# A change to a kernel

A Trainium2 kernel in raw Bass. Each change is traced through the code before it is run; then its result is given, and at the end why.

## The inputs

From the reference program:

~~~python
kernel_name = 'mk_adaln_attn_ffn_d1_seqx_r4_bd2cd5'
~~~

The reference program's inputs, by name, type and shape:

~~~text
x: float32 [16, 256, 256]
itok_B_0_8: int32 [16]
itok_B_0_15: int32 [16]
L0_cond_W1: float32 [10, 256, 64]
L0_cond_b1: float32 [10, 64]
L0_cond_W2: float32 [10, 64, 256]
L0_cond_b2: float32 [10, 256]
L0_cond_gamma: float32 [10, 256]
L0_cond_beta: float32 [10, 256]
L0_attn_segment_pos: int32 [2, 512]
L0_attn_Wq: float32 [256, 256]
L0_attn_Wk: float32 [16, 256]
L0_attn_Wv: float32 [16, 256]
L0_attn_Wf: float32 [256, 256]
L0_attn_bf: float32 [256]
L0_cond2_fc1_w: float32 [1024, 256]
L0_cond2_fc1_b: float32 [1024]
L0_cond2_fc2_w: float32 [192, 1024]
L0_cond2_fc2_b: float32 [192]
L0_cond2_experts_w: float32 [16, 64, 1024]
L0_cond2_experts_b: float32 [16, 64]
L0_ffn_w1_w: float32 [1024, 256]
L0_ffn_w1_s: float32 [1024]
L0_ffn_w2_w: float32 [1024, 256]
L0_ffn_w2_s: float32 [1024]
L0_ffn_h1_w: float32 [1024, 1024]
L0_ffn_h1_s: float32 [1024]
L0_ffn_h2_w: float32 [1024, 1024]
L0_ffn_h2_s: float32 [1024]
L0_ffn_w3_w: float32 [256, 1024]
L0_ffn_w3_s: float32 [256]
~~~

## The kernel

This version passes the check below. Parts that the changes do not touch are left out, as marked.

~~~python
from contextlib import ExitStack
import numpy as np
import concourse.bass as bass
from concourse import mybir
F32 = mybir.dt.float32
F32R = mybir.dt.float32r
BF16 = mybir.dt.bfloat16
I32 = mybir.dt.int32
U16 = mybir.dt.uint16
ALU = mybir.AluOpType
ACT = mybir.ActivationFunctionType
AX = mybir.AxisListType
P = 128
B, T, D = 16, 256, 256
KD = D // P
NT = T // P
TOK = B * T
L, A = 10, 64
NH, HD = 16, 16
NP = NH // 2
SLOT = 64
MAX_ROW = 3 * HD
SLOTS = 3
V_ROWS = ((MAX_ROW + 2, 14), (SLOT + MAX_ROW + 2, 2))
HID = 1024
KH = HID // P
# ... lines 27 to 30 left out
HEAD = 1
# ... lines 32 to 49 left out
OP_RING = 3
# ... lines 51 to 65 left out
FIRST_BANKS = (4, 5, 6, 7, 4, 5, 0, 1)
# ... lines 67 to 72 left out
def build(nc, x_t, x_tok, lang, expert, cond_w1, cond_w2, cond_vec, w_q, w_kv, w_f, b_f, ident_d, mask_d, key_row_d,
          fc1_w, fc1_b, fc2_w, fc2_b, exp_w, exp_b, ffn_d, hid_d, ffn_s, out_t):
    ctx = ExitStack()
    with ctx:
        def sb(name, shape, dt=F32, where=ctx):
            return where.enter_context(nc.sbuf_tensor(name, shape, dt))
        def sem(name):
            return ctx.enter_context(nc.semaphore(name))
        banks = [ctx.enter_context(nc.psum_tensor(f"bank{i}", [P, 512], F32)) for i in range(8)]
        ring, side, max_bank, score_bank = banks[0:2], banks[2:4], banks[4:6], banks[6:8]
# ... lines 83 to 107 left out
        for name in """
                sp_settled pool_settled dve_settled raw_loaded const_loaded ffn_copied ffn_loaded const_made ident_made row_made
                front_loaded hidden_mm hidden_out adapted_mm u_out norm_t_mm norm_t_out q_mm q_hi q_low q_moved kv_mm keys_hi keys_out kv_out v_t_mm values_out
# ... lines 111 to 117 stand in the diff
                comb_made comb_checked comb_stored low_step bits_max bits_summed flag_ready
                yc_loaded yc_hi yc_split resid2_loaded sil_ready prod_ready in_mm h_mm w3_part out_mm
# ... lines 120 to 128 left out
        one = ExitStack()
        fc1_raw = sb("fc1_raw", [P, KD, HID], F32, one)
        xt = sb("xt", [P, KD, T], F32, one)
        xtok = sb("xtok", [P, NT, D], F32, one)
        w1c = sb("w1c", [P, KD, P], F32, one)
        w2c = sb("w2c", [A + 1, D], F32, one)
        vec = sb("vec", [P, 5], F32, one)
        wq = sb("wq", [P, KD, D], F32, one)
        wkv = sb("wkv", [P, KD, P], F32, one)
        h_t = sb("h_t", [A + 1, T], F32, one)
        u = sb("u", [P, NT, D], F32, one)
        stats = sb("stats", [P, NT, 6], F32, one)
        moments = sb("moments", [P, NT, 2], F32, one)
        veps = sb("veps", [P, NT], F32, one)
        half = sb("half", [P, NT], F32, one)
        rstd = sb("rstd", [P, NT], F32, one)
        norm = sb("norm", [P, NT, D], F32, one)
# ... lines 146 to 154 left out
        neg_max = sb("neg_max", [P, NT, NP, 2], F32, one)
        m2 = sb("m2", [P, NT, 2, 2, NP], F32, one)
# ... lines 157 to 164 left out
        wf = sb("wf", [P, KD, D], F32, one)
        bf = sb("bf", [P, KD], F32, one)
# ... lines 167 to 174 stand in the diff
        comb = [sb("comb0", [P, 8, HALF], F32, one), comb1]
        one.close()
# ... lines 177 to 204 left out
        def is_first(n):
            return isinstance(n, int) and n == 0
        def all_iterations(eng, iteration):
            iteration(-1, 2, True, True, False, False)
            iteration(0, 0, True, True, True, False)
            with eng.Fori(0, (B - 4) // SLOTS) as third:
                for step in (1, 2, 3):
                    iteration(SLOTS * third + step, step % SLOTS, True, True, True, True)
# ... lines 213 to 215 left out
        def settle(eng, name):
            eng.sem_inc(s[name], 1)
# ... lines 218 to 223 stand in the diff
                sp.dma_start(xt[:, :, :], x_t[:, :, bass.ds(n * T, T)]).then_inc(s["front_loaded"], 16)
                if is_first(n):
# ... lines 226 to 231 stand in the diff
                    settle(sp, "sp_settled")
                sp.dma_start(xtok[:, :, :], x_tok[bass.ds(n, 1)].rearrange("a p t d -> p (a t) d")).then_inc(s["front_loaded"], 16)
                sp.dma_start(vec[:, :], cond_vec[bass.ds(l, 1)].rearrange("a p c -> p (a c)")).then_inc(s["front_loaded"], 16)
            def load_resid(b):
# ... lines 236 to 241 stand in the diff
                for i, part in enumerate((q_high, q_rest, q_high)):
                    for par in range(2):
                        row = SLOT * par + HD * i
                        sp.dma_start(q_t[slot][row:row + HD, :, :].bitcast(F32), part[:, par, :].bitcast(F32)).then_inc(s["q_moved"], 16)
            def move_maxima(n, slot):
                sp.wait_ge(s["max_t_out"], n + 1)
                settle(sp, "sp_settled")
# ... lines 249 to 252 left out
            def store_x1(b):
                sp.wait_ge(s["x1_out"], HEAD + KD * (b + 1))
                sp.dma_start(x1_scratch[:, :, bass.ds(b * T, T)], x1[:, :, :]).then_inc(s["x1_stored"], 16)
# ... lines 256 to 297 left out
            sp.dma_start(ident[:, :], ident_d).then_inc(s["const_loaded"], 16)
            sp.dma_start(wq[:, :, :], w_q).then_inc(s["const_loaded"], 16)
            sp.dma_start(wkv[:, :, :], w_kv).then_inc(s["const_loaded"], 16)
            sp.dma_start(wf[:, :, :], w_f).then_inc(s["const_loaded"], 16)
            sp.dma_start(bf[:, :], b_f).then_inc(s["const_loaded"], 16)
# ... lines 303 to 309 left out
            load_front(1)
            sp.wait_ge(s["const_made"], 1)
            move_queries(0, 0)
            load_front(2)
            sp.wait_ge(s["const_made"], 3)
            move_queries(1, 1)
            move_maxima(0, 0)
            load_front(3)
# ... lines 318 to 321 left out
                sp.dma_start(comb[c][:, A21, :], hid_d[c, :, 3, :]).then_inc(comb_loaded[c % 2], 16)
            store_ffn()
# ... lines 324 to 330 stand in the diff
                    move_maxima(b + 1, (step + 1) % SLOTS)
# ... lines 332 to 337 stand in the diff
            move_maxima(B - 2, (B - 2) % SLOTS)
            sp.wait_ge(s["fc1_split"], KD)
            sp.dma_start(fc2_raw[:, :, :], fc2_w).then_inc(s["fc2_loaded"], 16)
# ... lines 341 to 346 stand in the diff
            ids = expert_ids(0)
            sp.wait_ge(s["adapted_mm"], B)
# ... lines 349 to 361 stand in the diff
                load_x(t + 1)
                ids = expert_ids(t + 1)
# ... lines 364 to 393 left out
        def _(pool):
            for name in HEAD_STARTED:
                pool.sem_inc(s[name], HEAD)
            nc.gpsimd.memset(q_t[0][:, :, :].bitcast(F32), 0.0).then_inc(s["const_made"], 1)
# ... lines 398 to 407 stand in the diff
            nc.gpsimd.tensor_copy(ident_b[:, :], ident[:, :]).then_inc(s["ident_made"], 1)
            def rstd_of(n):
                pool.wait_ge(s["veps_ready"], n + 1)
                if is_first(n):
                    pool.wait_ge(s["const_made"], 2)
                nc.gpsimd.tensor_tensor(rstd[:, :], veps[:, :], half[:, :], ALU.pow).then_inc(s["rstd_ready"], 1)
            def causal(b, f):
                pool.wait_ge(s["exp_done"], UNITS * b + 2 * f + 2)
                settle(pool, "pool_settled")
# ... lines 417 to 421 left out
            def iteration(b, slot, front, maxima, softmax, tail):
                last_front, last_maxima = front and isinstance(b, int) and b == B - 3, maxima and not front
                if softmax:
                    causal(b, 0)
                    causal(b, 1)
                if front:
# ... lines 428 to 430 left out
                elif last_maxima:
                    combine(0, 3)
                if softmax:
# ... lines 434 to 480 left out
        def _(act):
            def hidden(n):
                act.wait_ge(s["hidden_mm"], n + 1)
                nc.scalar.activation(h_t[0:A, :], side[0][0:A, 0:T], ACT.Relu, bias=vec[0:A, 4:5]).then_inc(s["hidden_out"], 1)
            def affine(n):
                act.wait_ge(s["norm_t_mm"], n + 1)
                for k in range(KD):
                    last = nc.scalar.activation(norm_t[:, k, :], side[0][:, k * T:(k + 1) * T], ACT.Identity,
                                                bias=vec[:, 2 + k:3 + k], scale=vec[:, k:k + 1])
                last.then_inc(s["norm_t_out"], 1)
            def queries_high(n):
                act.wait_ge(s["q_mm"], n + 1)
                if not is_first(n):
                    act.wait_ge(s["q_moved"], 96 * n)
                nc.scalar.activation(q_high[:, :, :], ring[0][:, :].rearrange("p (a t) -> p a t", a=2), ACT.Copy, scale=QSCALE).then_inc(s["q_hi"], 1)
            def keys_high(n, slot):
                act.wait_ge(s["kv_mm"], n + 1)
                nc.scalar.activation(kv[:, :], ring[1][:, 0:T], ACT.Copy).then_inc(s["kv_out"], 1)
# ... lines 499 to 502 left out
            def exponential(b, u):
                act.wait_ge(s["score_mm"], UNITS * b + u + 1)
                f, par = u // 2, u % 2
                first = score_fill(f)[0]
# ... lines 507 to 519 stand in the diff
                    act.wait_ge(s["maxima_moved"], 64 * n)
                nc.scalar.activation(m_t[:, :], max_bank[1][0:4 * NP, 0:T], ACT.Copy).then_inc(s["max_t_out"], 1)
            def iteration(b, slot, front, maxima, softmax, tail):
                if front:
                    hidden(b + 2)
                if tail:
                    products_out(b - 1, False)
                    products_out(b - 1, True)
                if softmax and not maxima:
                    act.wait_ge(s["maxima_moved"], 64 * B)
                    store_chunk(0)
                if softmax:
                    for u in range(0, 6):
                        exponential(b, u)
                if front:
# ... lines 535 to 543 stand in the diff
                if softmax:
                    exponential(b, 8)
                if front:
                    keys_high(b + 2, (slot + 2) % SLOTS)
                if softmax:
# ... lines 549 to 551 left out
                if maxima:
                    maxima_out(b + 1)
                if maxima and not front:
# ... lines 555 to 568 left out
            def check_chunk(c):
# ... lines 570 to 574 left out
                nc.scalar.activation(junk[:, :], low_halves(comb[c % 2][:, 0:STORED, :].rearrange("p s c -> p (s c)")), ACT.Copy,
                                     accum_out=low_sums[:, c:c + 1]).then_inc(s["comb_checked"], 1)
            def check_piece(t):
                act.wait_ge(s["comb_checked"], t + 2)
                nc.scalar.activation(junk[:, 0:PIECE], low_halves(ffn_w[:, t * PIECE:(t + 1) * PIECE]), ACT.Copy,
# ... lines 580 to 588 left out
            def cond2_tile(t):
                for m in range(KH):
                    if t == 0 and m == 0:
# ... lines 592 to 599 stand in the diff
                    if m >= 2:
                        act.wait_ge(s["act_ready"], HEAD + KH * t + m - 1)
                    elif t:
                        act.wait_ge(s["act_ready"], HEAD + KH * t)
                    bank = banks[m % 6 if t else FIRST_BANKS[m]]
                    nc.scalar.activation(g_raw[:, m % 2, :], bank[:, :], ACT.Gelu, bias=fc1_bias[:, m:m + 1]).then_inc(s["raw_ready"], 1)
# ... lines 606 to 612 left out
            act.wait_ge(s["raw_ready"], KH * TILES)
            act.sem_inc(s["phase2_over"], 1)
            act.wait_ge(s["phase2_over"], 4)
            def high(pair, o, k):
# ... lines 617 to 622 left out
                elif pair:
# ... lines 624 to 649 left out
                nc.scalar.activation(op_hi[:, o % OP_RING, k], x_blk[:, operand_home(o), k], ACT.Copy).then_inc(s["op_hi"], 1)
            def y_high(t):
                act.wait_ge(s["yc_loaded"], 16 * (t + 1))
                act.wait_ge(s["in_mm"], 2 * KH * (t - 1))
                nc.scalar.activation(yc_hi[:, t % 2], yc[:, :, :], ACT.Copy).then_inc(s["yc_hi"], 1)
# ... lines 655 to 660 left out
            def hidden_layer(pair, layer):
                run, at, o = 2 * pair + layer, HOMES[layer], PRODUCTS * layer
                sc = (SC_H1, SC_H2)[layer]
                def first_product(m):
                    act.wait_ge(s["h_mm"], KB * (PRODUCTS * run + P1) + m + 1)
                    act.wait_ge(s["c12_ready"], HEAD + KB * run)
                    nc.scalar.activation(u2[:, m, :], banks[m][:, :], ACT.Copy).then_inc(s["p1_out"], 1)
# ... lines 668 to 718 left out
        def _(dve):
            def add_adapted(n):
                dve.wait_ge(s["adapted_mm"], n + 1)
                nc.vector.tensor_tensor(u[:, :, :], side[1][:, :].rearrange("p (t d) -> p t d", t=NT), xtok[:, :, :], ALU.add).then_inc(s["u_out"], 1)
                dve.wait_ge(s["u_out"], n + 1)
                for t in range(NT):
                    nc.vector.bn_stats(stats[:, t, :], u[:, t, :]).then_inc(s["stats_ready"], 1)
                dve.wait_ge(s["stats_ready"], NT * (n + 1))
                settle(dve, "dve_settled")
                for t in range(NT):
                    nc.vector.bn_aggr(moments[:, t, :], stats[:, t, :]).then_inc(s["moments_ready"], 1)
                dve.wait_ge(s["moments_ready"], NT * (n + 1))
                nc.vector.tensor_scalar(veps[:, :], moments[:, :, 1], EPS, None, ALU.add).then_inc(s["veps_ready"], 1)
            def normalise(n):
                dve.wait_ge(s["rstd_ready"], n + 1)
                for t in range(NT):
                    nc.vector.tensor_scalar(norm[:, t, :], u[:, t, :], moments[:, t, 0:1], rstd[:, t:t + 1],
                                            ALU.subtract, ALU.mult).then_inc(s["norm_ready"], 1)
            def keys_low(n, slot):
                dve.wait_ge(s["keys_hi"], 2 * (n + 1))
                for par, rows in enumerate((slice(32, 64), slice(96, 128))):
                    nc.vector.tensor_tensor(keys[slot][rows, par, :], kv[rows, :], keys[slot][rows, par, :].bitcast(F32),
                                            ALU.subtract).then_inc(s["keys_out"], 1)
            def queries_low(n):
                dve.wait_ge(s["q_hi"], n + 1)
                nc.vector.scalar_tensor_tensor(out=q_rest[:, :, :], in0=ring[0][:, :].rearrange("p (a t) -> p a t", a=2), scalar=QSCALE,
                                               in1=q_high[:, :, :].bitcast(F32), op0=ALU.mult, op1=ALU.subtract).then_inc(s["q_low"], 1)
# ... lines 746 to 752 stand in the diff
                    at += rows
            def maximum(n, u):
                dve.wait_ge(s["max_mm"], UNITS * n + u + 1)
                t, first, pairs = max_unit(u)
                nc.vector.tensor_reduce(neg_max[:, t, first:first + pairs, :].rearrange("p c a -> p (c a)"),
                                        max_bank[u % 2][:, :].rearrange("p (c k) -> p c k", c=2 * pairs),
                                        AX.X, ALU.max, negate=True).then_inc(s["max_out"], 1)
# ... lines 760 to 764 left out
            def split_maxima(b):
                dve.wait_ge(s["max_out"], UNITS * (b + 1))
                nm = neg_max[:, :, :, :].rearrange("p t c a -> p t a c")
# ... lines 768 to 786 stand in the diff
                    split_fc1(b + 1)
                if maxima:
                    maximum(b + 1, 0)
                    maximum(b + 1, 1)
                if front:
                    add_adapted(b + 2)
                elif maxima:
                    split_x(0)
                else:
                    split_fc2b()
                    split_fc2a()
# ... lines 798 to 823 stand in the diff
                    split_maxima(b + 1)
                if front:
                    values_of(b + 2, (slot + 2) % SLOTS)
                if tail:
                    add_residual(b - 1)
# ... lines 829 to 841 left out
            def split_x(t):
                dve.wait_ge(s["xa_loaded"], 16 * (t + 1))
                if not is_first(t):
# ... lines 845 to 852 left out
            normalise(0)
            queries_low(0)
            keys_low(0, 0)
# ... lines 856 to 871 left out
            def cond2_tile(t, more):
                if not more:
                    fold_low()
                for m in range(KH):
                    dve.wait_ge(s["raw_ready"], KH * t + m + 1)
# ... lines 877 to 887 stand in the diff
                    dve.wait_ge(s["bits_summed"], 1)
# ... lines 889 to 891 left out
                if not is_first(t):
# ... lines 893 to 895 left out
                dve.wait_ge(s["unit_mm"], HEAD + (KH + KD) * t + KH + 2)
# ... lines 897 to 902 stand in the diff
            dve.wait_ge(s["y_ready"], HEAD + 3 * TILES)
# ... lines 904 to 910 left out
            def gated(pair, half, m):
# ... lines 912 to 915 left out
                nc.vector.scalar_tensor_tensor(out=x_blk[:, block, m % KB], in0=banks[(2 * m + 1) % 8][:, :], scalar=SC_W2[:, m:m + 1],
                                               in1=sil[:, m % 2, :], op0=ALU.mult, op1=ALU.mult).then_inc(s["prod_ready"], 1)
# ... lines 918 to 966 left out
            for pair in range(PAIRS):
# ... lines 968 to 984 left out
                for half in range(2):
                    if pair or half:
                        dve.wait_ge(s["out_stored"], HEAD + 16 * (2 * pair + half))
                    for m in range(KD):
                        dve.wait_ge(s["out_mm"], KD * (2 * pair + half) + m + 1)
                        nc.vector.scalar_tensor_tensor(out=outs[:, m, :], in0=banks[4 + 2 * half + m][:, :], scalar=SC_W3[:, m:m + 1], in1=resid2[:, half, m, :],
                                                       op0=ALU.mult, op1=ALU.add).then_inc(s["out_ready"], 1)
        @block.tensor
        def _(pe):
            mm = nc.tensor.matmul
            def adapter_in(n, tail):
# ... lines 996 to 1003 stand in the diff
            def adapter_out(n, tail):
                pe.wait_ge(s["hidden_out"], n + 1)
# ... lines 1006 to 1019 stand in the diff
                last.then_inc(s["norm_t_mm"], 1)
            def project_queries(n, tail):
                pe.wait_ge(s["norm_t_out"], n + 1)
                if tail:
                    pe.wait_ge(s["late_out"], n - 2)
                elif not is_first(n):
                    pe.wait_ge(s["q_low"], n)
                for m in range(KD):
                    for k in range(KD):
                        last = mm(ring[0][:, m * T:(m + 1) * T], wq[:, k, m * P:(m + 1) * P], norm_t[:, k, :], start=k == 0, stop=k == KD - 1)
                last.then_inc(s["q_mm"], 1)
            def project_keys(n, tail):
                if tail:
                    pe.wait_ge(s["early_out"], n - 2)
                elif not is_first(n):
                    pe.wait_ge(s["keys_out"], 2 * n)
                    pe.wait_ge(s["values_out"], 2 * n)
                for k in range(KD):
                    last = mm(ring[1][:, 0:T], wkv[:, k, :], norm_t[:, k, :], start=k == 0, stop=k == KD - 1)
                last.then_inc(s["kv_mm"], 1)
            def values_transposed(n):
                pe.wait_ge(s["kv_out"], n + 1)
                for t in range(NT):
                    last = nc.tensor.transpose(ring[1][:, T + t * P:T + (t + 1) * P], kv[:, t * P:(t + 1) * P], ident[:, :])
                last.then_inc(s["v_t_mm"], 1)
            def max_scores(n, slot, u):
                t, first, pairs = max_unit(u)
                dst = max_bank[u % 2]
                if u == 0:
                    pe.wait_ge(s["q_moved"], 96 * (n + 1))
                    pe.wait_ge(s["keys_out"], 2 * (n + 1))
                    if not is_first(n):
                        pe.wait_ge(s["max_out"], UNITS * n)
                elif u == 1 and not is_first(n):
                    pe.wait_ge(s["max_t_out"], n)
                elif u >= 2:
                    pe.wait_ge(s["max_out"], UNITS * n + u - 1)
                seen = P * (t + 1)
                for c in range(pairs):
                    mm(dst[:, 2 * c * seen:2 * (c + 1) * seen].rearrange("p (a k) -> p a k", a=2), q_t[slot][:, first + c, t * P:(t + 1) * P],
                       keys[slot][:, :, 0:seen], start=c == 0, stop=False)
                diag = dst[:, :].rearrange("p (h k) -> p h k", k=seen)[:, :, seen - P:seen]
                mm(diag, ident_b[:, :], mask[:, 0:2 * pairs, :], start=False, stop=True).then_inc(s["max_mm"], 1)
            def maxima_transposed(n):
                pe.wait_ge(s["m2_ready"], n + 1)
                for t in range(NT):
                    last = nc.tensor.transpose(max_bank[1][0:4 * NP, t * P:(t + 1) * P], m2[:, t].rearrange("p a i c -> p (a i c)"), ident[:, :])
                last.then_inc(s["max_t_mm"], 1)
            def scores(b, slot, u):
                if u == 0:
                    pe.wait_ge(s["maxima_moved"], 64 * (b + 1))
                if u >= 2 or not is_first(b):
                    pe.wait_ge(s["exp_done"], UNITS * b + u - 1)
                first, pairs, k0, q0 = score_fill(u // 2)
                par = u % 2
                mm(score_bank[par][:, :].rearrange("p (c t) -> p c t", c=pairs), keys[slot][:, par, k0:k0 + P], q_t[slot][:, first:first + pairs, q0:T],
                   start=True, stop=True).then_inc(s["score_mm"], 1)
            def products(b, slot, late, maxima):
                pe.wait_ge(s["masked"], FILLS * b + (6 if late else 3))
                if not maxima:
                    pe.wait_ge(s["late_out" if late else "early_out"], b)
                elif late:
# ... lines 1082 to 1086 left out
                for g in (2, 3) if late else (0, 1):
                    at = (g % 2) * T
                    for key_tile in range(NT):
                        for j in range(4):
                            c, par = j // 2, j % 2
                            rows = slice(32 * j, 32 * (j + 1))
                            if key_tile == 0:
                                last = mm(dst[rows, at:at + T], values[slot][:, 0, :], p0[:, g, par, c, :], start=True, stop=False)
                            else:
# ... lines 1096 to 1129 stand in the diff
                passes = [(w, v, k) for w, v in ((fc1_hi, xa_hi), (fc1_hi, xa_lo), (fc1_lo, xa_hi)) for k in range(KD)]
                for i, (w, v, k) in enumerate(passes):
                    last = mm(bank, w[:, k, cols], v[:, k, :], start=i == 0, stop=i == len(passes) - 1)
                last.then_inc(s["unit_mm"], 1)
            def first_tile(m):
                if m == 0:
                    pe.wait_ge(s["fc1_split"], KD)
                    pe.wait_ge(s["xa_split"], HEAD + 1)
                    pe.wait_ge(s["max_out"], UNITS * B)
                elif m == 1:
                    pe.wait_ge(s["max_t_out"], B)
                elif m in (2, 3):
                    pe.wait_ge(s["exp_done"], UNITS * B + m - 3)
                elif m in (4, 5):
                    pe.wait_ge(s["raw_ready"], m - 3)
                else:
                    pe.wait_ge(s["late_out" if m == 6 else "early_out"], B)
                hidden_tile(banks[FIRST_BANKS[m]][:, :], m)
            def iteration(b, slot, front, maxima, softmax, tail):
                ahead = (slot + 1) % SLOTS
                if front:
                    adapter_in(b + 2, tail)
                if tail:
                    products(b - 1, (slot + 2) % SLOTS, False, maxima)
                    products(b - 1, (slot + 2) % SLOTS, True, maxima)
                if front:
                    adapter_out(b + 2, tail)
                if maxima:
                    max_scores(b + 1, ahead, 0)
                    max_scores(b + 1, ahead, 1)
                if softmax and not maxima:
                    first_tile(0)
                    first_tile(1)
                if softmax:
                    scores(b, slot, 0)
                    scores(b, slot, 1)
                if maxima:
                    max_scores(b + 1, ahead, 2)
                    max_scores(b + 1, ahead, 3)
# ... lines 1169 to 1194 stand in the diff
                    scores(b, slot, 7)
                if front:
                    project_queries(b + 2, tail)
                if maxima:
                    max_scores(b + 1, ahead, 8)
                if softmax:
                    scores(b, slot, 8)
                if front:
                    project_keys(b + 2, tail)
                if maxima:
                    max_scores(b + 1, ahead, 9)
                if softmax:
# ... lines 1207 to 1218 stand in the diff
                    scores(b, slot, 11)
                if maxima:
                    maxima_transposed(b + 1)
            pe.wait_ge(s["row_made"], 2)
            adapter_in(0, False)
# ... lines 1224 to 1230 stand in the diff
            all_iterations(pe, iteration)
# ... lines 1232 to 1246 stand in the diff
                    for m in range(KH):
                        if m == 0:
                            pe.wait_ge(s["raw_ready"], KH * t)
                        elif m == 2:
                            pe.wait_ge(s["x1_out"], HEAD + KD * B)
                        elif m >= 6:
                            pe.wait_ge(s["raw_ready"], KH * t + m - 5)
                        hidden_tile(banks[m % 6][:, :], m)
                if not more:
                    pe.wait_ge(s["raw_ready"], KH * t + 3)
                    pe.wait_ge(s["bits_max"], 1)
                    mm(banks[2][0:1, 0:1], low_bits[:, :], ones[:, :], start=True, stop=True).then_inc(s["bits_summed"], 1)
                pe.wait_ge(s["y_ready"], HEAD + (1 + BT) * t)
                pe.wait_ge(s["fc2_split"], 1 + BT)
                for k in range(KH):
                    pe.wait_ge(s["act_ready"], HEAD + KH * t + k + 1)
                    for i, (w, v) in enumerate(((fc2a_hi, g_hi), (fc2a_hi, g_lo), (fc2a_lo, g_hi))):
                        last = mm(banks[6][:, :], w[:, k, :], v(k), start=k == 0 and i == 0, stop=k == KH - 1 and i == 2)
                last.then_inc(s["unit_mm"], 1)
                pe.wait_ge(s["expert_split"], HEAD + BT * (t + 1))
                for j in range(BT):
                    for k in range(KH):
                        for i, (w, v) in enumerate(((fc2b_hi, g_hi), (fc2b_hi, g_lo), (fc2b_lo, g_hi))):
                            last = mm(banks[7][:, j * T:(j + 1) * T], w[:, k, j, :], v(k)[:, j * T:(j + 1) * T],
# ... lines 1271 to 1276 stand in the diff
            pe.wait_ge(s["flag_ready"], 1)
            pe.sem_inc(s["phase2_over"], 1)
            def ffn(dt):
# ... lines 1280 to 1283 left out
                def unit(bank, at, m, half):
                    for k in range(KD):
                        for v in (yc_hi, yc_lo):
                            last = mm(bank, w_at(at, k, HID, m), read(v[:, half, k, :]), start=k == 0 and v is yc_hi, stop=k == KD - 1 and v is yc_lo)
                    last.then_inc(s["in_mm"], 1)
                def product(pair, layer, i):
# ... lines 1290 to 1293 left out
                    for m, k in order:
                        if k == 0:
# ... lines 1296 to 1300 left out
                            elif i == P2:
# ... lines 1302 to 1321 left out
                        for v in (op_hi, op_lo):
                            last = mm(banks[first_bank + m][:, :], w, read(v[:, q % OP_RING, k, :]),
                                      start=k == 0 and v is op_hi and i not in (P2, P3), stop=k == KB - 1 and v is op_lo, skip_group_check=i in (P2, P3))
                        if k == KB - 1:
                            last.then_inc(s["h_mm"], 1)
                def last_layer(pair, half):
                    for n in range(KH):
# ... lines 1329 to 1331 left out
                        for m in range(KD):
                            for v in (op_hi, op_lo):
                                last = mm(banks[4 + 2 * half + m][:, :], w_at(W3_AT, k, D, m), read(v[:, o % OP_RING, n % KB, :]),
                                          start=n == 0 and v is op_hi, stop=n == KH - 1 and v is op_lo)
                            if n == KH - 1:
                                last.then_inc(s["out_mm"], 1)
                            elif n == KB - 1 and m == KD - 1:
                                last.then_inc(s["w3_part"], 1)
# ... lines 1340 to 1367 left out
def tiles(a):
    a = np.ascontiguousarray(a)
    return np.ascontiguousarray(a.reshape(-1, P, a.shape[-1]).transpose(1, 0, 2))
def kernel(**inputs):
# ... lines 1372 to 1378 left out
    a["x_t"] = tiles(x.reshape(TOK, D).T)
    a["x_tok"] = x.reshape(B, NT, P, D).transpose(0, 2, 1, 3)
    a["lang"] = g["itok_B_0_8"].reshape(1, B)
    a["expert"] = g["itok_B_0_15"].reshape(1, B)
    a["cond_w1"] = g["L0_cond_W1"].reshape(L, KD, P, A).transpose(0, 2, 1, 3)
    a["cond_w2"] = np.concatenate([g["L0_cond_W2"], g["L0_cond_b2"][:, None, :]], 1)
    vec = z((L, P, 5), np.float32)
    vec[:, :, 0:2] = g["L0_cond_gamma"].reshape(L, KD, P).transpose(0, 2, 1)
    vec[:, :, 2:4] = g["L0_cond_beta"].reshape(L, KD, P).transpose(0, 2, 1)
    vec[:, 0:A, 4] = g["L0_cond_b1"]
    a["cond_vec"] = vec
    a["w_q"] = tiles(g["L0_attn_Wq"].T.reshape(D, NP, 2, HD).transpose(0, 2, 3, 1).reshape(D, D))
    w_kv = z((D, P), np.float32)
    for at in (0, 16, 32, 64, 80, 96):
        w_kv[:, at:at + HD] = g["L0_attn_Wk"].T
    at = 0
    for row, rows in V_ROWS:
# ... lines 1396 to 1402 stand in the diff
    a["mask_d"] = np.broadcast_to(np.where(k > q, -1e30, 0.0), (P, 4, P)).astype(ml_dtypes.bfloat16)
    key_row = z((P, 4), np.float32)
# ... lines 1405 to 1408 left out
    a["fc1_w"] = tiles(g["L0_cond2_fc1_w"].T)
    a["fc1_b"] = g["L0_cond2_fc1_b"].reshape(KH, P).T
    a["fc2_w"] = tiles(g["L0_cond2_fc2_w"].T)
    fc2_b = z((2, P, 1), np.float32)
    fc2_b.reshape(-1)[0:SHARED] = g["L0_cond2_fc2_b"]
    a["fc2_b"] = fc2_b
    a["exp_w"] = g["L0_cond2_experts_w"].reshape(E, PART, KH, P).transpose(0, 3, 2, 1)
    a["exp_b"] = g["L0_cond2_experts_b"].reshape(E, PART, 1)
    a["ffn_d"] = np.concatenate([tiles(g[f"L0_ffn_{n}_w"].T).reshape(P, -1) for n in ("w1", "w2", "w3")], 1)
    hid = np.stack([g[f"L0_ffn_{n}_w"].T for n in ("h1", "h2")]).reshape(2, 2, KB, P, 2, HALF)
    a["hid_d"] = np.stack([hid[:, j, :, :, i] for i, j in ((0, 0), (0, 1), (1, 1), (1, 0))], 3).reshape(CHUNKS, P, 4, HALF)
    a["ffn_s"] = np.concatenate([g[f"L0_ffn_{n}_s"].reshape(-1, P).T for n in ("w1", "w2", "h1", "h2", "w3")], 1)
# ... lines 1421 to 1431 left out
~~~

## The check

Each version is built for the chip and then run in the instruction-level simulator with its race detector on. The run must end, and the outputs must be finite and agree with the reference within bounds. A version can fail by a data race, a semaphore race, a deadlock, NaN or inf, wrong values, a read of memory that it has not written, or a refusal by the build. The simulator fills memory that was never written with NaN and refuses most reads of bytes that still belong to an earlier tile. The race detector takes semaphore waits and drains, with what follows from them, as order. Queue order serves between TensorE's matmuls and transposes, except in the row-tile case below; on another engine it does not order a compute instruction's write after an earlier compute instruction's read, whatever the distance. It also counts as data races, when nothing orders them, two engines on one PSUM bank and 32-partition quadrant, reads included; two matmuls from different row tiles of one tiling mode into one bank and quadrant; and two Pool instructions in which different Q7 cores both read or both write the same 16 partitions, the cores being counted from each operand's start partition. A wait on an engine's compute instruction covers its earlier compute instructions. Most reads of SBUF or PSUM bytes last written under another tensor's name are refused, padding included.

## Change 1, to the kernel above

~~~diff
--- before.py
+++ after.py
@@ -111,7 +111,7 @@
                 stats_ready moments_ready veps_ready rstd_ready norm_ready
                 max_mm max_out m2_hi m2_ready max_t_mm max_t_out maxima_moved
                 score_mm exp_done masked early_mm early_out late_mm late_out
-                pv_t_mm recip_done att_out att_t_mm att_t_out proj_mm x1_out resid_loaded x1_stored
+                pv_moved recip_done att_out proj_mm x1_out resid_loaded x1_stored
                 phase2_over fc1_hi_made fc1_split fc2_loaded fc2_hi_made fc2_split
                 xa_loaded xa_hi xa_split expert_loaded expert_hi expert_split bias_loaded
                 unit_mm raw_ready hi_ready act_ready y_ready y_stored
@@ -167,8 +167,8 @@
         ident = sb("ident", [P, P], F32, one)
         values = [sb(f"values{i}", [P, NT, 32], F32, one) for i in range(SLOTS)]
         pv = sb("pv", [P, 4, T], F32, one)
-        recip = sb("recip", [P, NT, NH], F32, one)
-        att = sb("att", [P, NT, D], F32, one)
+        att = sb("att", [P, KD, T], F32, one)
+        sums = sb("sums", [P, KD, T], F32, one)
         att_t = sb("att_t", [P, KD, T], F32, one)
         resid = sb("resid", [P, KD, T], F32, one)
         x1 = sb("x1", [P, KD, T], F32, one)
@@ -218,6 +218,9 @@
         @block.sync
         def _(sp):
             def load_front(n):
+                l = load_inputs(n)
+                load_rest(n, l)
+            def load_inputs(n):
                 l = sp.value_load(lang[0:1, bass.ds(n, 1)], min_val=0, max_val=L - 1)
                 if not is_first(n):
                     sp.wait_ge(s["adapted_mm"], n)
@@ -226,6 +229,8 @@
                     sp.wait_ge(s["row_made"], 2)
                 sp.dma_start(w1c[:, :, 0:A], cond_w1[bass.ds(l, 1)].rearrange("a p k h -> p (a k) h")).then_inc(s["front_loaded"], 16)
                 sp.dma_start(w2c[:, :], cond_w2[bass.ds(l, 1)].rearrange("a p h -> p (a h)")).then_inc(s["front_loaded"], 16)
+                return l
+            def load_rest(n, l):
                 if not is_first(n):
                     sp.wait_ge(s["u_out"], n)
                     sp.wait_ge(s["norm_t_out"], n)
@@ -236,6 +241,14 @@
                 if not is_first(b):
                     sp.wait_ge(s["x1_out"], HEAD + KD * b)
                 sp.dma_start(resid[:, :, :], x_t[:, :, bass.ds(b * T, T)]).then_inc(s["resid_loaded"], 16)
+            def move_products(b):
+                sp.wait_ge(s["late_out"], b + 1)
+                sp.wait_ge(s["early_out"], b + 1)
+                settle(sp, "sp_settled")
+                for j in range(4):
+                    rows = slice(64 * (j % 2), 64 * (j % 2 + 1))
+                    sp.dma_start(att[rows, j // 2, :], pv[32 * j:32 * j + HD, :, :]).then_inc(s["pv_moved"], 16)
+                    sp.dma_start(sums[rows, j // 2, :], pv[32 * j + HD:32 * (j + 1), :, :]).then_inc(s["pv_moved"], 16)
             def move_queries(n, slot):
                 sp.wait_ge(s["q_low"], n + 1)
                 settle(sp, "sp_settled")
@@ -324,7 +337,9 @@
             with sp.Fori(0, (B - 4) // SLOTS) as third:
                 for step in (1, 2, 3):
                     b = SLOTS * third + step
-                    load_front(b + 3)
+                    l = load_inputs(b + 3)
+                    move_products(b - 1)
+                    load_rest(b + 3, l)
                     move_queries(b + 2, (step + 2) % SLOTS)
                     store_x1(b - 1)
                     load_resid(b)
@@ -332,6 +347,7 @@
             sp.wait_ge(s["x1_stored"], HEAD + 16 * BT)
             sp.dma_start(xa[:, :, :], x1_scratch[:, :, 0:TW]).then_inc(s["xa_loaded"], 16)
             load_ffn()
+            move_products(B - 4)
             move_queries(B - 1, (B - 1) % SLOTS)
             store_x1(B - 4)
             load_resid(B - 3)
@@ -341,6 +357,7 @@
             sp.dma_start(fc2_bias[:, 0:1], fc2_b[0]).then_inc(s["bias_loaded"], 16)
             for j in range(BT):
                 sp.dma_start(fc2_bias[0:SHARED - P, 1 + j:2 + j], fc2_b[1, 0:SHARED - P]).then_inc(s["bias_loaded"], 16)
+            move_products(B - 3)
             store_x1(B - 3)
             load_resid(B - 2)
             move_maxima(B - 1, (B - 1) % SLOTS)
@@ -349,13 +366,15 @@
             sp.wait_ge(s["u_out"], B)
             load_expert(0, ids)
             load_expert_bias(0, ids)
+            move_products(B - 2)
             store_x1(B - 2)
             load_resid(B - 1)
             load_x(1)
             ids = expert_ids(1)
-            store_x1(B - 1)
+            move_products(B - 1)
             load_expert(1, ids)
             store_y(0)
+            store_x1(B - 1)
             load_expert_bias(1, ids)
             sp.wait_ge(s["x1_stored"], HEAD + 16 * B)
             for t in range(1, TILES - 1):
@@ -398,10 +417,7 @@
             nc.gpsimd.memset(half[:, :], -0.5).then_inc(s["const_made"], 1)
             nc.gpsimd.memset(q_t[1][:, :, :].bitcast(F32), 0.0).then_inc(s["const_made"], 1)
             for slot in range(SLOTS):
-                nc.gpsimd.memset(values[slot][:, :, :], 0.0).then_inc(s["const_made"], 1)
-            pool.wait_ge(s["const_made"], 3 + SLOTS)
-            for slot in range(SLOTS):
-                nc.gpsimd.memset(values[slot][:, :, HD:HD + 1], 1.0).then_inc(s["const_made"], 1)
+                nc.gpsimd.memset(values[slot][:, :, HD:2 * HD], 1.0).then_inc(s["const_made"], 1)
             nc.gpsimd.memset(q_t[2][:, :, :].bitcast(F32), 0.0).then_inc(s["const_made"], 1)
             nc.gpsimd.memset(ones[:, :], 1.0).then_inc(s["const_made"], 1)
             pool.wait_ge(s["const_loaded"], 112)
@@ -507,13 +523,12 @@
                 dst = p1[:, first // 4, par] if f in LATE else p0[:, first // 2, par]
                 nc.scalar.activation(dst.rearrange("p c t -> p (c t)"), score_bank[par][:, :], ACT.Exp).then_inc(s["exp_done"], 1)
             def products_out(b, late):
+                if not is_first(b):
+                    act.wait_ge(s["pv_moved"], 128 * b)
                 act.wait_ge(s["late_mm" if late else "early_mm"], b + 1)
                 g = 2 if late else 0
                 nc.scalar.activation(pv[:, g:g + 2, :], ring[0 if late else 1][:, :].rearrange("p (g t) -> p g t", g=2),
                                      ACT.Copy).then_inc(s["late_out" if late else "early_out"], 1)
-            def attention_out(b):
-                act.wait_ge(s["att_t_mm"], b + 1)
-                nc.scalar.activation(att_t[:, :, :], side[1][:, :].rearrange("p (k t) -> p k t", k=KD), ACT.Copy).then_inc(s["att_t_out"], 1)
             def maxima_out(n):
                 act.wait_ge(s["max_t_mm"], n + 1)
                 if not is_first(n):
@@ -535,9 +550,6 @@
                     affine(b + 2)
                 if softmax:
                     exponential(b, 6)
-                if tail:
-                    attention_out(b - 1)
-                if softmax:
                     exponential(b, 7)
                 if front:
                     queries_high(b + 2)
@@ -592,8 +604,6 @@
                         products_out(B - 1, False)
                     elif t == 0 and m == 2:
                         products_out(B - 1, True)
-                    elif t == 0 and m == 5:
-                        attention_out(B - 1)
                     if m == 3 and t + 2 < CHUNKS:
                         load_chunk(t + 2)
                     act.wait_ge(s["unit_mm"], HEAD + (KH + KD) * t + m + 1)
@@ -746,7 +756,7 @@
             def values_of(n, slot):
                 dve.wait_ge(s["v_t_mm"], n + 1)
                 if n in (0, 1, 2) if isinstance(n, int) else False:
-                    dve.wait_ge(s["const_made"], 3 + 2 * SLOTS)
+                    dve.wait_ge(s["const_made"], 3 + SLOTS)
                 src, at = ring[1][:, T:2 * T].rearrange("p (t c) -> p t c", t=NT), 0
                 for row, rows in V_ROWS:
                     nc.vector.tensor_copy(values[slot][:, :, at:at + rows], src[:, :, row:row + rows]).then_inc(s["values_out"], 1)
@@ -768,19 +778,19 @@
                 nc.vector.tensor_copy(m2[:, :, :, 0, :].bitcast(F32R), nm).then_inc(s["m2_hi"], 1)
                 dve.wait_ge(s["m2_hi"], b + 1)
                 nc.vector.tensor_tensor(m2[:, :, :, 1, :].bitcast(F32R), nm, m2[:, :, :, 0, :], ALU.subtract).then_inc(s["m2_ready"], 1)
-            def attention(b, t):
-                dve.wait_ge(s["pv_t_mm"], NT * b + t + 1)
-                o = side[t][:, :].rearrange("p (h c) -> p h c", h=NH)
-                nc.vector.reciprocal(recip[:, t, :], o[:, :, HD]).then_inc(s["recip_done"], 1)
-                dve.wait_ge(s["recip_done"], NT * b + t + 1)
-                nc.vector.tensor_tensor(att[:, t, :].rearrange("p (h c) -> p h c", h=NH), o[:, :, 0:HD],
-                                        recip[:, t, :].rearrange("p (h c) -> p h c", c=1).broadcast_to([P, NH, HD]), ALU.mult).then_inc(s["att_out"], 1)
+            def attention(b):
+                dve.wait_ge(s["pv_moved"], 128 * (b + 1))
+                nc.vector.reciprocal(sums[:, :, :], sums[:, :, :]).then_inc(s["recip_done"], 1)
+                dve.wait_ge(s["recip_done"], b + 1)
+                if not is_first(b):
+                    dve.wait_ge(s["proj_mm"], b)
+                nc.vector.tensor_tensor(att_t[:, :, :], att[:, :, :], sums[:, :, :], ALU.mult).then_inc(s["att_out"], 1)
             def add_residual(b):
                 dve.wait_ge(s["resid_loaded"], 16 * (b + 1))
                 dve.wait_ge(s["x1_stored"], HEAD + 16 * b)
                 dve.wait_ge(s["proj_mm"], b + 1)
                 for m in range(KD):
-                    nc.vector.scalar_tensor_tensor(out=x1[:, m, :], in0=side[0][:, m * T:(m + 1) * T], scalar=bf[:, m:m + 1], in1=resid[:, m, :],
+                    nc.vector.scalar_tensor_tensor(out=x1[:, m, :], in0=side[1][:, m * T:(m + 1) * T], scalar=bf[:, m:m + 1], in1=resid[:, m, :],
                                                    op0=ALU.add, op1=ALU.add).then_inc(s["x1_out"], 1)
             def iteration(b, slot, front, maxima, softmax, tail):
                 if not tail:
@@ -798,26 +808,22 @@
                 if maxima:
                     maximum(b + 1, 2)
                     maximum(b + 1, 3)
+                    maximum(b + 1, 4)
+                if front:
+                    normalise(b + 2)
+                if maxima:
+                    for u in range(5, 8):
+                        maximum(b + 1, u)
+                if front:
+                    queries_low(b + 2)
+                if maxima:
+                    maximum(b + 1, 8)
+                if front:
+                    keys_low(b + 2, (slot + 2) % SLOTS)
+                if maxima:
+                    maximum(b + 1, 9)
                 if tail:
-                    attention(b - 1, 0)
-                if maxima:
-                    maximum(b + 1, 4)
-                if tail:
-                    attention(b - 1, 1)
-                if maxima:
-                    maximum(b + 1, 5)
-                if front:
-                    normalise(b + 2)
-                if maxima:
-                    for u in range(6, 8):
-                        maximum(b + 1, u)
-                if front:
-                    queries_low(b + 2)
-                if maxima:
-                    for u in range(8, 10):
-                        maximum(b + 1, u)
-                if front:
-                    keys_low(b + 2, (slot + 2) % SLOTS)
+                    attention(b - 1)
                 if maxima:
                     maximum(b + 1, 10)
                     maximum(b + 1, 11)
@@ -877,11 +883,8 @@
                     nc.vector.tensor_copy(g_hi(m), g_raw[:, m % 2, :]).then_inc(s["hi_ready"], 1)
                     dve.wait_ge(s["hi_ready"], KH * t + m + 1)
                     nc.vector.tensor_tensor(g_lo(m), g_raw[:, m % 2, :], g_hi(m).bitcast(F32), ALU.subtract).then_inc(s["act_ready"], 1)
-                    if is_first(t) and m == 2:
-                        attention(B - 1, 0)
-                        attention(B - 1, 1)
-                    if is_first(t) and m == 5:
-                        add_residual(B - 1)
+                if is_first(t):
+                    attention(B - 1)
                 if more:
                     split_x(t + 1)
                 else:
@@ -897,6 +900,7 @@
                 for j in range(BT):
                     nc.vector.tensor_scalar(y[:, 1, j * T:(j + 1) * T], banks[7][:, j * T:(j + 1) * T], fc2_bias[:, 1 + j:2 + j], None, ALU.add).then_inc(s["y_ready"], 1)
             cond2_tile(0, True)
+            add_residual(B - 1)
             with dve.Fori(1, TILES - 1) as t:
                 cond2_tile(t, True)
             cond2_tile(TILES - 1, False)
@@ -996,8 +1000,6 @@
                 pe.wait_ge(s["front_loaded"], 80 * (n + 1))
                 if not is_first(n):
                     pe.wait_ge(s["norm_t_out"], n)
-                    if tail:
-                        pe.wait_ge(s["x1_out"], HEAD + KD * (n - 3))
                 for k in range(KD):
                     last = mm(side[0][:, 0:T], w1c[:, k, :], xt[:, k, :], start=k == 0, stop=k == KD - 1)
                 last.then_inc(s["hidden_mm"], 1)
@@ -1006,14 +1008,12 @@
                 if not is_first(n):
                     pe.wait_ge(s["u_out"], n)
                     if tail:
-                        pe.wait_ge(s["att_t_out"], n - 3)
+                        pe.wait_ge(s["x1_out"], HEAD + KD * (n - 3))
                 for t in range(NT):
                     last = mm(side[1][:, t * D:(t + 1) * D], h_t[:, t * P:(t + 1) * P], w2c[:, :], start=True, stop=True)
                 last.then_inc(s["adapted_mm"], 1)
-            def norm_transposed(n, tail):
+            def norm_transposed(n):
                 pe.wait_ge(s["norm_ready"], NT * (n + 1))
-                if tail:
-                    pe.wait_ge(s["att_out"], NT * (n - 3) + 1)
                 for k in range(KD):
                     for t in range(NT):
                         last = nc.tensor.transpose(side[0][:, k * T + t * P:k * T + (t + 1) * P], norm[:, t, k * P:(k + 1) * P], ident[:, :])
@@ -1096,34 +1096,15 @@
                                 last = mm(dst[rows, at + P:at + T], values[slot][:, 1, :], p1[:, g // 2, par, 2 * (g % 2) + c, :],
                                           start=False, stop=True)
                 last.then_inc(s["late_mm" if late else "early_mm"], 1)
-            def products_transposed(b, t, front):
-                if t == 0:
-                    pe.wait_ge(s["early_out"], b + 1)
-                    pe.wait_ge(s["late_out"], b + 1)
-                    if front:
-                        pe.wait_ge(s["hidden_out"], b + 4)
-                    else:
-                        pe.wait_ge(s["x1_out"], HEAD + KD * b)
-                elif front:
+            def project_out(b, front):
+                pe.wait_ge(s["att_out"], b + 1)
+                if front:
                     pe.wait_ge(s["u_out"], b + 4)
                 else:
-                    pe.wait_ge(s["att_t_out"], b)
-                for g in range(4):
-                    last = nc.tensor.transpose(side[t][:, g * P:(g + 1) * P], pv[:, g, t * P:(t + 1) * P], ident[:, :])
-                last.then_inc(s["pv_t_mm"], 1)
-            def attention_transposed(b):
-                pe.wait_ge(s["att_out"], NT * (b + 1))
-                for k in range(KD):
-                    for t in range(NT):
-                        last = nc.tensor.transpose(side[1][:, k * T + t * P:k * T + (t + 1) * P], att[:, t, k * P:(k + 1) * P], ident[:, :])
-                last.then_inc(s["att_t_mm"], 1)
-            def project_out(b, front):
-                pe.wait_ge(s["att_t_out"], b + 1)
-                if front:
-                    pe.wait_ge(s["norm_t_out"], b + 4)
+                    pe.wait_ge(s["x1_out"], HEAD + KD * b)
                 for m in range(KD):
                     for k in range(KD):
-                        last = mm(side[0][:, m * T:(m + 1) * T], wf[:, k, m * P:(m + 1) * P], att_t[:, k, :], start=k == 0, stop=k == KD - 1)
+                        last = mm(side[1][:, m * T:(m + 1) * T], wf[:, k, m * P:(m + 1) * P], att_t[:, k, :], start=k == 0, stop=k == KD - 1)
                 last.then_inc(s["proj_mm"], 1)
             def hidden_tile(bank, m):
                 cols = slice(m * P, (m + 1) * P)
@@ -1169,26 +1150,20 @@
                 if softmax:
                     scores(b, slot, 2)
                     scores(b, slot, 3)
-                if tail:
-                    products_transposed(b - 1, 0, front)
                 if maxima:
                     max_scores(b + 1, ahead, 4)
                 if softmax:
                     scores(b, slot, 4)
-                if tail:
-                    products_transposed(b - 1, 1, front)
                 if maxima:
                     max_scores(b + 1, ahead, 5)
                 if softmax:
                     scores(b, slot, 5)
                 if front:
-                    norm_transposed(b + 2, tail)
+                    norm_transposed(b + 2)
                 if maxima:
                     max_scores(b + 1, ahead, 6)
                 if softmax:
                     scores(b, slot, 6)
-                if tail:
-                    attention_transposed(b - 1)
                 if maxima:
                     max_scores(b + 1, ahead, 7)
                 if softmax:
@@ -1207,12 +1182,12 @@
                     scores(b, slot, 9)
                 if maxima:
                     max_scores(b + 1, ahead, 10)
+                if softmax:
+                    scores(b, slot, 10)
+                if maxima:
+                    max_scores(b + 1, ahead, 11)
                 if tail:
                     project_out(b - 1, front)
-                if softmax:
-                    scores(b, slot, 10)
-                if maxima:
-                    max_scores(b + 1, ahead, 11)
                 if front:
                     values_transposed(b + 2)
                 if softmax:
@@ -1224,7 +1199,7 @@
             adapter_out(0, False)
             pe.wait_ge(s["const_loaded"], 112)
             pe.wait_ge(s["ident_made"], 1)
-            norm_transposed(0, False)
+            norm_transposed(0)
             project_queries(0, False)
             project_keys(0, False)
             values_transposed(0)
@@ -1232,15 +1207,8 @@
             products(B - 1, 0, False, False)
             first_tile(2)
             products(B - 1, 0, True, False)
-            first_tile(3)
-            products_transposed(B - 1, 0, False)
-            products_transposed(B - 1, 1, False)
-            first_tile(4)
-            first_tile(5)
-            attention_transposed(B - 1)
-            first_tile(6)
-            project_out(B - 1, False)
-            first_tile(7)
+            for m in range(3, KH):
+                first_tile(m)
             def cond2_tile(t, more):
                 if not is_first(t):
                     pe.wait_ge(s["xa_split"], HEAD + t + 1)
@@ -1271,6 +1239,7 @@
                                       start=k == 0 and i == 0, stop=k == KH - 1 and i == 2)
                 last.then_inc(s["unit_mm"], 1)
             cond2_tile(0, True)
+            project_out(B - 1, False)
             with pe.Fori(1, TILES - 1) as t:
                 cond2_tile(t, True)
             cond2_tile(TILES - 1, False)
@@ -1396,7 +1365,7 @@
         w_kv[:, row:row + rows] = g["L0_attn_Wv"].T[:, at:at + rows]
         at += rows
     a["w_kv"] = tiles(w_kv)
-    a["w_f"] = tiles(g["L0_attn_Wf"].T)
+    a["w_f"] = tiles(g["L0_attn_Wf"].T.reshape(4, 4, HD, D).transpose(1, 2, 0, 3).reshape(D, D))
     a["b_f"] = g["L0_attn_bf"].reshape(KD, P).T
     a["ident_d"] = np.eye(P, dtype=np.float32)
     q, k = np.arange(P)[:, None, None], np.arange(P)[None, None, :]
~~~

### Trace

1. The diff, hunk by hunk.
   - Names: `pv_t_mm`, `att_t_mm`, `att_t_out` go and `pv_moved` comes.
   - SBUF: `recip` goes, `sums` [128,2,256] comes, `att` becomes [128,2,256].
   - SP: `load_front` is split in two, and `move_products` makes eight DMAs from `pv`. Calls are placed in the loop and the tail, and `store_x1(B - 1)` moves behind `store_y(0)`.
   - Pool: `values` columns 16:32 become 1.0 and the zeroing goes.
   - ACT: `products_out` gains a `pv_moved` wait and `attention_out` goes.
   - DVE: `values_of` waits for 6, `attention(b)` uses `sums` and `att_t`, `add_residual` reads `side[1]` (bank 3). The order of maxima and the tail calls change.
   - PE: both transposes of the product path go, `project_out` writes bank 3, and the waits in `adapter_in`, `adapter_out` and `norm_transposed` change. The last projection follows `cond2_tile(0)`.
   - Host: `w_f` rows are permuted.

2. Do the moved rows match the permuted weights? `products` puts head 2(2g+c)+par = 4g+j at partitions 32j..32j+31 of group g. The DMA source `pv[32 * j:32 * j + HD, :, :]` is walked as (d,g,t), 16×4×256. Its destination is 64×256, so row 64(j%2)+4d+g of block j//2. The global row is 64j+4d+g. `reshape(4, 4, HD, D).transpose(1, 2, 0, 3)` splits a head row as (g,j,d) and stores (j,d,g), row 64j+4d+g. For j=3, g=2, d=5 both give 214, and the head is 11. The unlike shapes are the mirror of `move_queries`, which sends 128×256 into 16×8×256. Only dim 0 steps partitions. The mapping agrees.

3. Are the denominators present in all 16 rows? Values are 32 columns wide. `V_ROWS` widths 14+2 fill 0:16 and the memset fills 16:32 with ones, so every `pv` row 32j+16+d holds its head's sum. The same walk fills `sums`, and j=0..3 covers 128 partitions in both blocks. Nothing is left unwritten for `reciprocal`. The in-place result is followed by `dve.wait_ge(s["recip_done"], b + 1)` before the multiply, the wait the Trainium skill's VectorE page asks for.

4. `const_made`: q_t[0] 1, half 2, q_t[1] 3, values 4..6, q_t[2] 7, ones 8. The `values_of` wait is 3+3=6, and the printed SP and Pool waits are 1, 3 and 2. The call of `move_queries(2, 2)` stands in lines 318 to 321, not shown. Its memset is ordered anyway: Pool's `ident_made` comes later and PE waits for it before the first `norm_transposed`, which leads to `q_low`. No printed wait exceeds 8.

5. `pv_moved`: eight DMAs at 16 give 128 per b. Could a later block's increments satisfy an earlier wait? `move_products(b)` needs `late_out` b+1, and that ACT write needs `pv_moved` 128b, all earlier DMAs. `attention(b)` waits for 128(b+1), the full total before block b+1 can issue. For the first looped trip, block 0, the ACT wait is 0. At block 6 it is 768, at 15 it is 1920, and the DVE waits are 128, 896 and 2048. This is the full-count wait required by the Trainium skill's DMA page.

6. Can new DMAs overwrite `att` or `sums` still being read? PE runs `project_out(b-1)` after `att_out` b, then products(b) in its next iteration. `late_mm`, `late_out` and the SP wait carry that order to the DMA. For block 15, projection 14 stands in iteration 15, ahead of products(15). `pv` itself is protected by ACT's wait. `att_t` is overwritten only after `proj_mm` b. All three hazards close.

7. Bank 2 loses the projection. It keeps hidden and normalised transposes, both read by ACT. `adapter_in(n)` keeps `norm_t_out` n. `norm_transposed` follows `norm_ready`, which descends from `adapted_mm` and hence `hidden_out`. Dropping `x1_out` there exposes nothing.

8. Bank 3 in iteration 6: `adapter_out(8)` waits `u_out` 8 and `x1_out` 1+2·5=11, so block 4's residual read is finished. `project_out(5)` waits `u_out` 9, so add_adapted(8) has read. `add_residual(5)` waits `proj_mm` 6. In iteration 14, projection 13 waits `x1_out` 1+26=27, block 12 read. ACT no longer reads this bank.

9. Does the new order hang in the loop? SP in trip b waits `adapted_mm` b+3, reached in PE iteration b early, then moves products b-1 before waiting on `norm_t_out`. DVE reaches attention(b-1) after maximum 9. PE needs only maximum 9 for `max_scores` 11 and then waits `att_out`, so DVE is not waiting on that projection. Moving normalise one maximum earlier requires only `rstd_ready`. queries_low follows max 7, with `project_queries` after max_scores 7. keys_low follows max 8, with `project_keys` after max_scores 8. Each producer is reachable.

10. Tail trips: move_products(12) precedes move_queries(15). Block 13 comes after the fc2 loads. Block 14 follows load_expert(0), whose printed waits are satisfied in iteration 13. Block 15 needs `late_out` 16, produced in ACT tile 0 at m=2. DVE then finishes eight activations and attention(15). Because this move precedes `load_expert(1, ids)`, SP cannot block DVE while waiting for expert 0 to be split.

11. After tile 0, `store_y(0)` can finish without x1 of block 15. PE then projects into bank 3, with `x1_out` 31 and `att_out` 16. DVE adds the residual after `resid_loaded` 256 and `x1_stored` 1+240, and SP stores it. FIRST_BANKS avoids bank 3. Tile 1 enters banks 2 and 3 only after m==2 waits `x1_out` 33. Tile 0's outputs use 6 and 7. No cycle or bank overlap appears.

12. Could the later last block meet reused SBUF? Lines 177 to 204 and the `load_expert` body are not shown, so the addresses of later tensors beside `att_t`, `wf`, `resid` and `x1` cannot be checked. Net growth is 2048-128 = 1920 bytes per partition, and no total can be formed. This stays open without printed evidence of harm.

13. Did removed waits protect `values` for block 15? DVE attention(13) follows values_of(15), and `project_out(13)` waits `att_out` 14 before products(15). That order remains.

14. The riskiest new access is the DMA overwrite of `att` and `sums`, closed by `pe.wait_ge(s["att_out"], b + 1)` and the following `late_mm`/`late_out` chain. The printed arithmetic, counts and bank orders agree. The forecast is a pass, with the unseen phase-two layout as the remaining risk.

Verdict before the run: it passes the check (chance of passing: 80 in 100).

### Result

The version failed with a data race.

~~~text
PsumBankConflict: PSUM bank conflict (core 0): PE WRITE(bank6) and the earlier Activation READ(bank6) both use PSUM bank 6, partitions 0-31, and nothing orders them: the earlier instruction is Activation instruction #357 and engine PE is only synchronized with Activation instructions through #356.
Prior Instruction I-2098 : ACT Activation wait:S[act_ready]>=2 out=[dt.float32@g_raw_set:[[1024, 128], [1, 512]]] in=[dt.float32@bank6_set:[[512, 128], [1, 512]], dt.float32@fc1_bias_set+2:[[8, 128], [1, 1]], 1, 0] func=ActivationFunctionType.Gelu  update:S[raw_ready]++1
Current Instruction I-7241 :  PE Matmult wait:S[act_ready]>=2 out=[dt.float32@bank6_set:[[512, 128], [1, 512]]] in=[dt.float32r@g_parts0_set:[[4096, 128], [1, 512]], dt.float32r@fc2a_hi_set:[[1024, 128], [1, 128]]] start_tensor_calc=True stop_tensor_calc=False tile_size=(128, 128) tile_position=(0, 0) 
~~~

## Trying a fix

The message sets a matmul from `g_parts0` and `fc2a_hi` into bank 6 against Activation #357, a Gelu reading bank 6. `FIRST_BANKS[2]` is 6, so this is hidden tile 2 of tile 0, which makes `raw_ready` 3. The matmul with k=0 waits `act_ready` 2, which covers only tile 0; `first_tile(5)` waits `raw_ready` 2, and `first_tile(6)` waits `late_out`, the copy just before that Gelu, hence #356. Formerly `attention_transposed(B - 1)` waited for `att_out`, which DVE made after consuming `raw_ready` 3. Moving attention behind the tile removed that order. PE needs `raw_ready` 3 before `banks[6]`; after the loop over `first_tile` the wait holds back no hidden tile. Bank 7, read at m=3, is safe: its output waits for `act_ready` 9.

~~~diff
--- before.py
+++ after.py
@@ -1210,4 +1210,5 @@
             for m in range(3, KH):
                 first_tile(m)
+            pe.wait_ge(s["raw_ready"], 3)
             def cond2_tile(t, more):
                 if not is_first(t):
~~~

The wait orders the bank 6 Gelu before the first fc2a matmul. It cannot hang: that Gelu needs unit 2, the late product and `act_ready` 2, all of which PE has already fed. No count changes, since `raw_ready` has no head start. The remaining risk is a second fault behind this one: `att`, `sums`, `wf` and `att_t` now live longer in tile 0, and the unseen layout may place later tensors over them. Chance of passing: 77 in 100.

The patched version passed the check.

The run confirms that the missing order on bank 6 was the one fault the check met; the patched version was not run on a chip. The wait cures it with no more order than that read needs, and gives up only a start on `banks[6]` before the read ends. "All of which PE has already fed" leaves out `pv_moved` 1920, which `products_out(B - 1, True)` needs from SP; that adds no hang, since `first_tile(6)` has already waited for `late_out` 16, which follows it. The same wait inside `first_tile(7)` would serve too, but would hold its matmuls back.

## Why change 1 failed

The deciding rule is on the Trainium skill's PSUM page: a TensorE write and a ScalarE read must not meet in one bank and quadrant. Before the change the attention path stood among the hidden tiles, ahead of the output matmuls; its `att_t_out` wait covered m=3 as well.

On a chip nothing orders them, so an overlap would raise the collision error and corrupt Gelu's input. Whether real timing overlaps them is not run.

The trace in hindsight. Step 11 went wrong: "Tile 0's outputs use 6 and 7. No cycle or bank overlap appears." It compared these banks with the moved projection in bank 3, but not with tile 0's own hidden units in banks 6 and 7.

The removed calls between `first_tile(3)` and `first_tile(7)` were treated as data flow only, and the waits that went with them were not listed for this pair. The Gelu's own wait could not help either: `HEAD + KH * t + m - 1` is 2 at m=2, the same `act_ready` value that the matmul with k=0 asks for, so it cannot place the Gelu before the matmul.

Step 14's "bank orders agree" falls with it. Step 7 and step 13 examined removed waits only for bank 2 and `values`. The counts checked in steps 5, 8 and 12 stand on recount, and the patched version passed without a change to any of them.

To carry over. When a change removes or moves calls between matmuls on PE, list each wait that goes with them and, for every PSUM bank written afterwards, recount whether the remaining waits cover that bank's last read or write by another engine, unrelated tiles included.
